# Spectral codomain attention block followed by a gated triangle multiplication in float32

A Trainium2 kernel in raw Bass, and a series of changes to it. Each change is traced through the code, then its result is given.

Five engine blocks each run a two-trip `Fori` over the batch, after a setup in which the vector block builds coefficients and a table that is stored to `kernels_dram`. The image sits in `big1` and `big2`, and `za` and `zb` hold transform coefficients. Four PSUM banks are read by the scalar engine and four by the vector engine. The tensor engine fills a bank and raises `act_full` or `vec_full`, the reader raises `act_done` or `vec_done`, and four priming increments on each of the latter let the first four units open. `set_dve` holds the tensor, scalar and gpsimd blocks until setup is over, and `link` orders dependent instructions inside one engine.

## The inputs

The reference program's inputs, by name, type and shape:

~~~text
x: float32 [2, 128, 128, 128]
L0_conv_norm1_w: float32 [1]
L0_conv_norm1_b: float32 [1]
L0_conv_kqv_wr: float32 [3, 1, 8, 16, 8]
L0_conv_kqv_wi: float32 [3, 1, 8, 16, 8]
L0_conv_kqv_bias: float32 [3, 8]
L0_conv_kqv_sw: float32 [3, 8, 1]
L0_conv_kqv_sb: float32 [3, 8]
L0_conv_p_wr: float32 [8, 1, 32, 16]
L0_conv_p_wi: float32 [8, 1, 32, 16]
L0_conv_p_bias: float32 [1]
L0_conv_p_sw: float32 [1, 8]
L0_conv_p_sb: float32 [1]
L0_conv_attn_norm_w: float32 [1]
L0_conv_attn_norm_b: float32 [1]
L0_conv_norm2_w: float32 [4]
L0_conv_norm2_b: float32 [4]
L0_conv_mix_wr: float32 [2, 4, 4, 32, 16]
L0_conv_mix_wi: float32 [2, 4, 4, 32, 16]
L0_conv_mix_bias: float32 [2, 4]
L0_conv_mix_sw: float32 [2, 4, 4]
L0_conv_mix_sb: float32 [2, 4]
L0_conv_mon_w: float32 [4]
L0_conv_mon_b: float32 [4]
L1_conv_Wa1: float32 [128, 16]
L1_conv_ba1: float32 [16]
L1_conv_Wa2: float32 [128, 16]
L1_conv_ba2: float32 [16]
L1_conv_Wb1: float32 [128, 16]
L1_conv_bb1: float32 [16]
L1_conv_Wb2: float32 [128, 16]
L1_conv_bb2: float32 [16]
L1_conv_ln2_g: float32 [16]
L1_conv_ln2_b: float32 [16]
L1_conv_Wg: float32 [128, 128]
L1_conv_bg: float32 [128]
L1_conv_Wz: float32 [16, 128]
L1_conv_bz: float32 [128]
~~~

## The kernel

This version passes the check below. Parts that the changes do not touch are left out, as marked.

~~~python
from contextlib import ExitStack
import numpy as np
import concourse.bass as bass
from concourse import mybir
F32 = mybir.dt.float32
ALU = mybir.AluOpType
ACT = mybir.ActivationFunctionType
AX = mybir.AxisListType
BATCH = 2
N = 128
HW = N * N
HEADS = 8
KX, KY = 32, 16
CH = 8
TILE = 512
TILES = HW // TILE
C = 16
EPS = 1e-5
L0, L1 = 8.0, float(np.sqrt(128.0))
DC = L0 * L0
KX_ORDER = np.concatenate([np.arange(0, 16), -np.arange(1, 17)])
CONST_PARTS = [("fh", 65), ("fw", 128), ("inv1", 1024), ("inv2", 512), ("f2w", 32), ("f2h", 512),
               ("swap", 128), ("varw", 256), ("ident", 128), ("ones", 128), ("quad", 128), ("rho", 1)]
COL_PARTS = [("n2w", 1), ("n2b", 1), ("monw", 1), ("monb", 1), ("bz", 1), ("bg", 1), ("lng", 1),
             ("lnb", 1), ("kq", 256), ("mix", 512), ("mixrev", 64), ("skip", 256),
             ("wz", 1024), ("wg", 128), ("wab", 64)]
VEC_PARTS = [("sw", 24), ("sb", 24), ("bias", 24), ("psw", 8), ("n1w", 1), ("n1b", 1), ("pbias", 1),
             ("psb", 1), ("anw", 1), ("anb", 1), ("pdc", 8), ("bab", 64), ("mixsb", 256)]
def spans(parts):
    at, out = 0, {}
    for name, n in parts:
        out[name] = slice(at, at + n)
        at += n
    return out, at
CONST, CONST_N = spans(CONST_PARTS)
COL, COL_N = spans(COL_PARTS)
VEC, VEC_N = spans(VEC_PARTS)
def inverse_rows(za, c):
    return za[:, :].rearrange("p (h r k) -> p k r h", r=2, k=KY)[:, 2 * c:2 * c + 2]
class Units:
    def __init__(self, parts):
        self.at, self.n = {}, 0
        for name, n in parts:
            self.at[name] = self.n
            self.n += n
        assert self.n % 4 == 0, self.n
    def __call__(self, name, k=0):
        return self.at[name] + k
AU = Units([("st1", 32), ("st2", 8), ("xft", 8), ("xct", 2), ("pt", 2), ("inv0", 8), ("y", 32),
            ("swap0", 2), ("inv1", 8), ("p1", 40), ("zh", 4), ("swap1", 2), ("inv2", 8), ("p2", 32),
            ("x2t", 32), ("znt", 4), ("g", 32)])
VU = Units([("sum", 1), ("sbc", 1), ("gram", 1), ("sc", 2), ("u", 2), ("fy", 2), ("inv0", 8),
            ("rows", 1), ("var0", 1), ("inv1", 8), ("h1t", 32), ("zh", 4), ("hc", 2), ("var1", 1),
            ("inv2", 8), ("gn2", 1), ("bias", 1), ("ab", 16), ("z", 4), ("fin", 64)])
def gelu_unit(g):
    return AU("p1", g + max(0, (g - 2) // 4))
def zf_unit(k):
    return AU("p1", min(4 * k + 6, 32) + k)
def zz_unit(g):
    return VU("fin", 0 if g == 0 else 2 * g - 1)
def back_unit(g):
    return VU("fin", min(2 * g + 2, 63))
class Signal:
    def __init__(self, nc, ctx, name, per):
        self.sem, self.per = ctx.enter_context(nc.semaphore(name)), per
    def wait(self, eng, b, n):
        eng.wait_ge(self.sem, b * self.per + n)
def bc(ap, axis, n):
    v = ap.unsqueeze(axis)
    shape = list(v.shape)
    shape[axis] = n
    return v.to_broadcast(shape)
DVE_STEPS = 121
POOL_STEPS = 20
def build(nc, x, const, cols, vec, proj, kernels_dram, out):
    ctx = ExitStack()
    with ctx:
        def sb(name, n, parts=N):
            return ctx.enter_context(nc.sbuf_tensor(name, [parts, n], F32))
        def sig(name, per):
            return Signal(nc, ctx, name, per)
        big1, big2 = sb("big1", HW), sb("big2", HW)
        za, zb = sb("za", 4096), sb("zb", 4096)
        cst, col, vc = sb("cst", CONST_N), sb("col", COL_N), sb("vc", VEC_N)
        def K(name):
            return cst[:, CONST[name]]
        def W(name):
            return col[:, COL[name]]
        def B(name):
            return vc[:, VEC[name]]
# ... lines 91 to 97 left out
        def part(n, size=1024):
            return big2[:, 1024 * n:1024 * n + size]
        xcg, xc, xs = part(0), part(1), part(2)
        xct, xst = part(3, 512), part(4, 512)
        rh = [part(5, 512), big2[:, 5632:6144]]
        t2 = [part(6), part(7)]
        sc, prob, pt = part(8), part(9), part(10)
# ... lines 105 to 117 left out
        xr = [za[:, 0:2048], za[:, 2048:4096]]
        h1w = sb("h1w", 4 * TILE)
        s12, mr_bc, root = sb("s12", 256), sb("mr_bc", 256), sb("root", 128)
        fws, gram, sbc, tq, tu = (sb(n, m) for n, m in (("fws", 128), ("gram", 128), ("sbc", 128), ("tq", 128), ("tu", 128)))
        at_, bt, dmat, m1s = (sb(n, 128) for n in ("at", "bt", "dmat", "m1s"))
        diag, crow = sb("diag", 384), sb("crow", 256)
        gs, sm = sb("gs", 128), sb("sm", 64)
        bn = sb("bn", TILES * 6)
        wabs, wgs, nm, bab, wzs = sb("wabs", 64), sb("wgs", 128), sb("nm", 128), sb("bab", 64), sb("wzs", 1024)
        mrt, mit, ccol, wsum = sb("mrt", 32), sb("mit", 32), sb("ccol", 8), sb("wsum", 8)
        pj, crt = big1[0:HEADS, 1024:3202], big1[0:HEADS, 4096:5120]
        banks_a = [ctx.enter_context(nc.psum_tensor(f"bank_a{i}", [N, TILE], F32)) for i in range(4)]
        banks_v = [ctx.enter_context(nc.psum_tensor(f"bank_v{i}", [N, TILE], F32)) for i in range(4)]
        def A(n):
            return banks_a[n % 4]
        def V(n):
            return banks_v[n % 4]
        loaded = sig("loaded", 0)
        set_dve, set_pe, set_crt, set_step = (sig(n, 0) for n in ("set_dve", "set_pe", "set_crt", "set_step"))
        act_full, act_done = sig("act_full", AU.n), sig("act_done", AU.n)
        vec_full, vec_done = sig("vec_full", VU.n), sig("vec_done", VU.n)
        dve_step, pool_step = sig("dve_step", DVE_STEPS), sig("pool_step", POOL_STEPS)
        root_ask, root_got = sig("root_ask", 7), sig("root_got", 9)
        x_in = [sig(f"x_in{j}", 16) for j in range(8)]
        xh_in = [sig(f"xh_in{s}", 64) for s in range(4)]
        squared, square_used = sig("squared", 8), sig("square_used", 8)
        sums_ready, gn_ready, fw_ready, diag_ready = (sig(n, 1) for n in ("sums_ready", "gn_ready", "fw_ready", "diag_ready"))
        gx_ready = sig("gx_ready", 8)
        xf_ready, xc_ready, low_ready = (sig(n, 1) for n in ("xf_ready", "xc_ready", "low_ready"))
        rh_t2, rh_ready, rh_used = sig("rh_t2", 8), sig("rh_ready", 8), sig("rh_used", 6)
        score_ready, exp_ready, prob_ready, bt_ready = (sig(n, 1) for n in ("score_ready", "exp_ready", "prob_ready", "bt_ready"))
        cri_in = [sig(f"cri_in{s}", 64) for s in range(2)]
        wh_t2, wh_ready, wh_used = sig("wh_t2", 8), sig("wh_ready", 8), sig("wh_used", 7)
        rows_ready, poolmix, osq_ready, oc_ready = sig("rows_ready", 1), sig("poolmix", 2), sig("osq_ready", 2), sig("oc_ready", 2)
        coef2_ready, x2_half, scaled, x2_ready, stored = sig("coef2_ready", 1), sig("x2_half", TILES), sig("scaled", TILES), sig("x2_ready", TILES), sig("stored", 128)
        xr_in = [sig(f"xr_in{s}", 64) for s in range(2)]
        gn2_ready, w2_ready, prod_ready, ab_ready = sig("gn2_ready", 1), sig("w2_ready", 1), sig("prod_ready", 16), sig("ab_ready", 16)
        zn_ready = sig("zn_ready", 1)
        block = ctx.enter_context(nc.Block())
        @block.sync
        def _(sync):
            sync.dma_start(cst[:, :], const).then_inc(loaded.sem, 16)
            sync.dma_start(col[:, :], cols).then_inc(loaded.sem, 16)
            sync.dma_start(vc[:, :], vec.to_broadcast([N, VEC_N])).then_inc(loaded.sem, 16)
            sync.dma_start(pj, proj).then_inc(loaded.sem, 16)
            set_crt.wait(sync, 0, 1)
            sync.dma_start(kernels_dram, crt).then_inc(stored.sem, 16)
            with sync.Fori(0, BATCH) as b:
                first = sync.snap(b * N)
                xb = x.rearrange("b t h w -> (b t) h w")[bass.ds(first, N)]
                ob = out.rearrange("b t h w -> (b t) h w")[bass.ds(first, N)]
                stored.wait(sync, b, 16)
                for j in range(16):
                    if j >= 4:
                        act_done.wait(sync, b, AU("st1", 2 * j - 7) + 5)
                    sync.dma_start(xh[j % 4], xb[8 * j:8 * j + 8].rearrange("t h w -> h t w"))\
                        .then_inc(xh_in[j % 4].sem, 16)
                    if j % 2 == 1:
                        k = j // 2
                        sync.dma_start(big1[:, 2048 * k:2048 * k + 2048],
                                       xb[:, 16 * k:16 * k + 16].rearrange("t h w -> t (h w)"))\
                            .then_inc(x_in[k].sem, 16)
                for h in range(HEADS):
                    if h >= 2:
                        wh_ready.wait(sync, b, h - 1)
                        wh_t2.wait(sync, b, h - 1)
                    else:
                        vec_done.wait(sync, b, VU("sc", 1) + 5)
                    sync.dma_start(cri[h % 2], kernels_dram[h:h + 1, :].to_broadcast([N, 1024]))\
                        .then_inc(cri_in[h % 2].sem, 16)
                for j in range(8):
                    if j < 2:
                        vec_full.wait(sync, b, VU("inv2", 7) + 1)
                    else:
                        x2_half.wait(sync, b, 4 * (j - 1))
                    sync.dma_start(xr[j % 2], xb[:, 16 * j:16 * j + 16].rearrange("t h w -> t (h w)"))\
                        .then_inc(xr_in[j % 2].sem, 16)
                for j in range(8):
                    vec_done.wait(sync, b, back_unit(4 * j + 3) + 5)
                    sync.dma_start(ob[:, 16 * j:16 * j + 16].rearrange("t h w -> t (h w)"),
                                   big2[:, 2048 * j:2048 * j + 2048]).then_inc(stored.sem, 16)
            stored.wait(sync, BATCH, 16)
        @block.tensor
        def _(pe):
            mm, tr = nc.tensor.matmul, nc.tensor.transpose
            loaded.wait(pe, 0, 64)
            mm(banks_v[0][:, 0:1], W("wz")[:, 0:N], W("lnb"), start=True, stop=True).then_inc(set_pe.sem, 1)
            set_dve.wait(pe, 0, 1)
            with pe.Fori(0, BATCH) as b:
                def open_a(n):
                    act_done.wait(pe, b, n + 1)
                def open_v(n):
                    vec_done.wait(pe, b, n + 1)
                def a_read(n):
                    act_done.wait(pe, b, n + 5)
                def v_read(n):
                    vec_done.wait(pe, b, n + 5)
                def inverse(k, coef):
                    for c in range(CH):
                        u = c // 2
                        bank = V(VU(f"inv{k}", u)) if c % 2 else A(AU(f"inv{k}", u))
                        (open_v(VU(f"inv{k}", u)) if c % 2 else open_a(AU(f"inv{k}", u)))
                        mm(bank[:, :], coef[:, N * c:N * c + N], inv1[:, 512 * (c > 0):512 * (c > 0) + 512],
                           start=True, stop=True).then_inc(vec_full.sem if c % 2 else act_full.sem, 1)
                    a_read(AU(f"inv{k}", 3))
                    v_read(VU(f"inv{k}", 3))
                    for q in range(8):
# ... lines 225 to 227 left out
                        for j in range(4):
                            g = 4 * q + j
                            last = tr(bank[:, N * j:N * j + N], za[:, N * g:N * g + N], ident)
                        last.then_inc(vec_full.sem if q % 2 else act_full.sem, 1)
                    a_read(AU(f"inv{k}", 7))
                    v_read(VU(f"inv{k}", 7))
                def tile(unit, weights, image, g):
                    open_a(unit)
                    mm(A(unit)[:, :], weights, image[:, TILE * g:TILE * g + TILE], start=True, stop=False)
                    mm(A(unit)[:, :], zb[:, N * g:N * g + N], K("inv2"), start=False, stop=True)\
                        .then_inc(act_full.sem, 1)
                for q in range(16):
# ... lines 240 to 249 left out
                open_v(n)
                mm(V(n)[:, 0:256], ones, s12[:, :], start=True, stop=True).then_inc(vec_full.sem, 1)
                fw_ready.wait(pe, b, 1)
                for u in range(8):
# ... lines 254 to 264 left out
                open_v(n)
                mm(V(n)[:, 0:N], ones, diag[:, 0:N], start=True, stop=True).then_inc(vec_full.sem, 1)
                xf_ready.wait(pe, b, 1)
                for u in range(8):
# ... lines 269 to 276 left out
                for c in range(32):
                    if c % 4 == 0:
                        a_read(AU("xft", c // 4))
                    last = mm(V(n)[:, 0:N], zb[:, N * c:N * c + N], zb[:, N * c:N * c + N], start=c == 0, stop=c == 31)
                last.then_inc(vec_full.sem, 1)
                xc_ready.wait(pe, b, 1)
                for u, src in enumerate((xc, xs)):
# ... lines 284 to 289 left out
                for h in range(HEADS):
# ... lines 291 to 294 left out
                    for c in range(4):
                        last = mm(V(n)[:, N * (h % 4):N * (h % 4) + N], xct[:, N * c:N * c + N],
                                  rh[h % 2][:, N * c:N * c + N], start=c == 0, stop=c == 3)
                    last.then_inc(vec_full.sem if h % 4 == 3 else rh_used.sem, 1)
                prob_ready.wait(pe, b, 1)
                for u in range(2):
# ... lines 301 to 308 left out
                for h in range(HEADS):
# ... lines 310 to 312 left out
                    for c in range(CH):
                        last = mm(V(VU("u", 1 - c // 4))[:, N * (c % 4):N * (c % 4) + N], wh[h % 2][:, N * c:N * c + N],
                                  pt[:, N * h:N * h + N], start=h == 0 and c % 4 == 0,
                                  stop=h == HEADS - 1 and c > 0, skip_group_check=True)
                    last.then_inc(wh_used.sem if h < HEADS - 1 else vec_full.sem, 1)
                bt_ready.wait(pe, b, 1)
                mm(V(VU("u", 1))[:, 0:N], dmat[:, :], at_[:, :], start=False, stop=True,
                   skip_group_check=True).then_inc(vec_full.sem, 1)
                for u in range(2):
                    n = VU("fy", u)
                    open_v(n)
                    for j in range(4):
                        c = 4 * u + j
                        last = mm(V(n)[:, N * j:N * j + N], xcg[:, N * c:N * c + N], bt[:, :], start=True, stop=True)
                    last.then_inc(vec_full.sem, 1)
                v_read(VU("u", 1))
                inverse(0, ul)
# ... lines 330 to 335 left out
                open_v(n)
                mm(V(n)[:, 0:384], ones, diag[:, :], start=True, stop=True).then_inc(vec_full.sem, 1)
                def mix(layer):
                    v_read(VU("hc", 1) if layer else VU("rows"))
# ... lines 340 to 347 left out
                    for c in range(CH):
                        last = mm(V(n)[:, 0:N], varw[:, N * (c > 0):N * (c > 0) + N], osq[:, N * c:N * c + N],
                                  start=c == 0, stop=c == CH - 1)
                    last.then_inc(vec_full.sem, 1)
                    oc_ready.wait(pe, b, layer + 1)
                    inverse(layer + 1, oc)
                varw = K("varw")
                mix(0)
                def turn(g):
                    n = VU("h1t", g)
                    a_read(gelu_unit(g))
                    open_v(n)
                    for j in range(4):
                        at = TILE * g + N * j
                        last = tr(V(n)[:, N * j:N * j + N], big2[:, at:at + N], ident)
                    last.then_inc(vec_full.sem, 1)
                def rows(g):
                    n = zf_unit(g // 4)
                    v_read(VU("h1t", g))
                    if g % 4 == 0:
                        open_a(n)
                    for j in range(4):
                        row = 4 * (g % 4) + j
                        last = mm(A(n)[:, 32 * row:32 * row + 32], h1w[:, TILE * (g % 4) + N * j:TILE * (g % 4) + N * j + N],
                                  K("f2w"), start=True, stop=True)
                    if g % 4 == 3:
                        last.then_inc(act_full.sem, 1)
# ... lines 375 to 381 left out
                for q in range(8):
# ... lines 383 to 388 left out
                    for j in range(4):
                        c = 4 * q + j
                        last = tr(bank[:, N * j:N * j + N], za[:, N * c:N * c + N], ident)
                    last.then_inc(vec_full.sem if q % 2 else act_full.sem, 1)
                a_read(AU("zh", 3))
                v_read(VU("zh", 3))
                for u in range(2):
                    n = VU("hc", u)
                    open_v(n)
                    for j in range(4):
                        c = 4 * u + j
                        for v in range(4):
                            r = 4 * c + v
                            last = mm(V(n)[:, N * j:N * j + N], f2h[:, N * v:N * v + N], zb[:, N * r:N * r + N],
                                      start=v == 0, stop=v == 3)
                    last.then_inc(vec_full.sem, 1)
                mix(1)
                for g in range(TILES):
                    tile(AU("p2", g), W("skip")[:, N:2 * N], big2, g)
                for g in range(TILES):
                    n = AU("x2t", g)
                    x2_ready.wait(pe, b, g + 1)
                    open_a(n)
                    for j in range(4):
# ... lines 413 to 417 left out
                open_v(n)
                mm(V(n)[:, 0:2], K("quad"), sm[:, 40:42], start=True, stop=True).then_inc(vec_full.sem, 1)
                n = VU("bias")
                w2_ready.wait(pe, b, 1)
                open_v(n)
                mm(V(n)[:, 0:64], nm[:, :], wabs[:, :], start=True, stop=True)
                mm(V(n)[:, 64:65], wgs[:, :], nm[:, 0:1], start=True, stop=True).then_inc(vec_full.sem, 1)
                rows_t = big1[:, :].rearrange("p (h t) -> p h t", t=N)
                for u in range(16):
                    n = VU("ab", u)
                    open_v(n)
                    for j in range(16):
                        i = 16 * (u % 8) + j
                        lhs = rows_t[:, :, i] if u < 8 else rows_t[:, i, :]
                        last = mm(V(n)[:, 32 * j:32 * j + 32], lhs, wabs[:, 32 * (u // 8):32 * (u // 8) + 32],
                                  start=True, stop=True)
                    last.then_inc(vec_full.sem, 1)
                ab_ready.wait(pe, b, 16)
                for u in range(4):
                    n = VU("z", u)
                    open_v(n)
                    for j in range(4):
                        c = 4 * u + j
                        last = mm(V(n)[:, N * j:N * j + N], af[:, c, :], bf[:, c, :], start=True, stop=True)
                    last.then_inc(vec_full.sem, 1)
                zn_ready.wait(pe, b, 1)
                for u in range(4):
# ... lines 445 to 451 left out
                def turn_back(g):
                    n = back_unit(g)
                    v_read(zz_unit(g))
                    open_v(n)
                    for j in range(4):
                        last = tr(V(n)[:, N * j:N * j + N], ow[g % 2][:, N * j:N * j + N], ident)
                    last.then_inc(vec_full.sem, 1)
                for g in range(TILES + 1):
                    if g < TILES:
# ... lines 461 to 466 left out
                        for j in range(4):
                            h = 4 * g + j
                            last = mm(V(n)[:, N * j:N * j + N], wzs[:, N * (h % 8):N * (h % 8) + N], znt[:, h // 8, :],
                                      start=True, stop=True)
                        last.then_inc(vec_full.sem, 1)
                    if g >= 1:
                        turn_back(g - 1)
        @block.scalar
        def _(act):
            loaded.wait(act, 0, 64)
            set_dve.wait(act, 0, 1)
            with act.Fori(0, BATCH) as b:
                roots = [0]
                def full(n):
                    act_full.wait(act, b, n + 1)
                def copy(dst, src, scale=None):
                    if scale is None:
                        nc.scalar.activation(dst, src, ACT.Copy).then_inc(act_done.sem, 1)
                    else:
                        nc.scalar.activation(dst, src, ACT.Copy, scale=scale).then_inc(act_done.sem, 1)
                def square_root(n, unit=None):
                    if unit is None:
                        roots[0] += 1
                        root_ask.wait(act, b, roots[0])
                    else:
                        vec_done.wait(act, b, unit + 5)
                    nc.scalar.activation(root[:, 0:n], root[:, 0:n], ACT.Sqrt, bias=sm[:, 63:64])\
                        .then_inc(root_got.sem, 1)
                def inverse(k):
                    for u in range(4):
                        full(AU(f"inv{k}", u))
                        copy(inverse_rows(za, 2 * u), A(AU(f"inv{k}", u))[:, :].rearrange("p (y r h) -> p y r h", y=2, r=2))
                    for u in range(4, 8):
                        full(AU(f"inv{k}", u))
                        q = 2 * (u - 4)
                        copy(zb[:, TILE * q:TILE * q + TILE], A(AU(f"inv{k}", u))[:, :])
# ... lines 503 to 537 left out
                def mix(layer):
                    for u in range(2):
                        full(AU(f"swap{layer}", u))
                        copy(hs[:, TILE * u:TILE * u + TILE], A(AU(f"swap{layer}", u))[:, :])
                    square_root(N, VU(f"var{layer}"))
                    inverse(layer + 1)
                mix(0)
                def row_transforms(k):
                    full(zf_unit(k))
                    copy(za[:, :].rearrange("p (k h) -> p h k", h=N)[:, 16 * k:16 * k + 16, :],
                         A(zf_unit(k))[:, :].rearrange("p (h k) -> p h k", k=32))
                for g in range(TILES):
                    full(gelu_unit(g))
                    nc.scalar.activation(big2[:, TILE * g:TILE * g + TILE], A(gelu_unit(g))[:, :], ACT.Gelu)\
                        .then_inc(act_done.sem, 1)
                    if g >= 5 and (g - 5) % 4 == 0:
                        row_transforms((g - 5) // 4)
# ... lines 555 to 562 left out
                square_root(1)
                coef2_ready.wait(act, b, 1)
                for g in range(TILES + 2):
                    if g < TILES:
                        at = slice(TILE * g, TILE * g + TILE)
                        nc.scalar.activation(big2[:, at], big2[:, at], ACT.Identity, bias=sm[:, 31:32],
                                             scale=sm[:, 30:31]).then_inc(scaled.sem, 1)
                    if g >= 2:
                        n = AU("x2t", g - 2)
# ... lines 572 to 583 left out
                for g in range(TILES):
                    full(AU("g", g))
                    if g >= 2:
                        vec_done.wait(act, b, zz_unit(g - 2) + 5)
                    nc.scalar.activation(gt[g % 2], A(AU("g", g))[:, :], ACT.Sigmoid, bias=sm[:, 50:51])\
                        .then_inc(act_done.sem, 1)
        @block.gpsimd
        def _(pool):
            loaded.wait(pool, 0, 64)
            set_dve.wait(pool, 0, 1)
            tt = nc.gpsimd.tensor_tensor
            with pool.Fori(0, BATCH) as b:
                steps = [0]
                def link(ins):
                    steps[0] += 1
                    ins.then_inc(pool_step.sem, 1)
                    pool_step.wait(pool, b, steps[0])
                def gx(j):
                    v = big1[:, 2048 * j:2048 * j + 2048].rearrange("p (h w) -> p h w", w=N)
                    link(tt(v, v, bc(mr_bc[:, 0:N], 1, 16), ALU.subtract))
                    tt(v, v, bc(mr_bc[:, N:2 * N], 1, 16), ALU.mult).then_inc(gx_ready.sem, 1)
                gn_ready.wait(pool, b, 1)
                act_done.wait(pool, b, AU("st1", 31) + 5)
                for j in range(3):
                    gx(j)
                low_ready.wait(pool, b, 1)
                for h in range(HEADS):
                    if h >= 2:
                        rh_ready.wait(pool, b, h - 1)
                    tt(t2[h % 2][:, 0:512].rearrange("p (c t) -> p c t", t=N), xst.rearrange("p (c t) -> p c t", t=N),
                       bc(mit[:, :].rearrange("p (c h) -> p c h", h=HEADS)[:, :, h], 2, N), ALU.mult)\
                        .then_inc(rh_t2.sem, 1)
                for h in range(HEADS):
                    cri_in[h % 2].wait(pool, b, 16 * (h // 2 + 1))
                    if h >= 2:
                        wh_ready.wait(pool, b, h - 1)
                    elif h == 0:
                        rh_ready.wait(pool, b, HEADS)
                    tt(t2[h % 2].rearrange("p (y r k) -> p y r k", r=2, k=KX), xs.rearrange("p (y r k) -> p y r k", r=2, k=KX),
                       bc(cri[h % 2][:, 512:1024].rearrange("p (y k) -> p y k", k=KX), 2, 2), ALU.mult)\
                        .then_inc(wh_t2.sem, 1)
                for j in range(3, 8):
                    gx(j)
                def mix(layer):
                    w = W("mix")[:, 256 * layer + 128:256 * layer + 256].rearrange("p (c i o) -> p c i o", c=CH, i=4)
                    src = hs.rearrange("p (c g i) -> p c g i", c=CH, i=4)
                    act_done.wait(pool, b, AU(f"swap{layer}", 1) + 5)
                    for i in range(4):
                        dst = (tmpp if i else accp).rearrange("p (c g o) -> p c g o", c=CH, o=4)
                        link(tt(dst, bc(src[:, :, :, i], 3, 4), bc(w[:, :, i, :], 2, 32), ALU.mult))
                        if 0 < i < 3:
                            link(tt(accp, accp, tmpp, ALU.add))
                    tt(accp, accp, tmpp, ALU.add).then_inc(poolmix.sem, 1)
                mix(0)
                mix(1)
                for g in range(TILES):
                    at = slice(TILE * g, TILE * g + TILE)
                    x2_half.wait(pool, b, g + 1)
                    scaled.wait(pool, b, g + 1)
                    tt(big2[:, at], big2[:, at], big1[:, at], ALU.add).then_inc(x2_ready.sem, 1)
                assert steps[0] == POOL_STEPS, ("POOL_STEPS", steps[0])
        @block.vector
        def _(dve):
# ... lines 647 to 649 left out
            def step(ins):
                count[0] += 1
                ins.then_inc(set_step.sem, 1)
                set_step.wait(dve, 0, count[0])
            v.memset(sm[:, 63:64], EPS)
            v.memset(dmat[:, :], 0.0)
# ... lines 656 to 679 left out
            step(tt(mit[:, :], qr, ki, ALU.mult))
            step(tt(gs[:, 0:32], qi, kr, ALU.mult))
            step(tt(mit[:, :], mit[:, :], gs[:, 0:32], ALU.subtract))
            step(ts(mrt[:, :], mrt[:, :], K("rho"), None, ALU.mult))
            step(ts(mit[:, :], mit[:, :], K("rho"), None, ALU.mult))
            step(tt(mrt[0:1, 0:8], mrt[0:1, 0:8], wsum[0:1, :], ALU.add))
            step(tt(gs[0:1, 32:40], cbk[0:1, :], qr[0:1, 0:8], ALU.mult))
            step(ts(mit[0:1, 0:8], gs[0:1, 32:40], -1.0, None, ALU.mult))
            step(tt(mrt[32:33, 0:8], cbk[32:33, :], cbq[32:33, :], ALU.mult))
            step(tt(mit[32:33, 0:8], cbq[32:33, :], kr[32:33, 0:8], ALU.mult))
            step(tt(ccol[:, :], B("pdc"), B("psw"), ALU.add))
            step(tt(ccol[:, :], ccol[:, :], cbv, ALU.mult))
            step(tt(gs[:, 40:41], B("pbias"), B("psb"), ALU.add))
            step(tt(ccol[:, 0:1], ccol[:, 0:1], gs[:, 40:41], ALU.add))
            step(ts(ccol[:, :], ccol[:, :], DC, None, ALU.mult))
            vsum = sm[:, 0:8]
# ... lines 696 to 698 left out
            step(ts(wzs[:, :], W("wz"), W("lng"), None, ALU.mult))
            set_pe.wait(dve, 0, 1)
            step(tt(sm[:, 9:10], banks_v[0][:, 0:1], W("bz"), ALU.add))
            f4 = [pj[:, 512 * i:512 * i + 512] for i in range(4)]
            for i, op in enumerate((ALU.add, ALU.subtract, ALU.add, ALU.subtract)):
                step(tt(f4[i][:, 0:KX], f4[i][:, 0:KX], pj[:, 2048 + 32 * i:2080 + 32 * i], op))
                step(ts(f4[i][:, 0:KX], f4[i][:, 0:KX], 0.5, None, ALU.mult))
            swv8, psw8 = pj[:, 2176:2177], pj[:, 2177:2178]
            cr, ci = crt[:, 0:512], crt[:, 512:1024]
            tmp8, vr8 = big1[0:8, 0:512], big1[0:8, 512:1024]
            step(ts(vr8, f4[2], swv8, None, ALU.add))
            step(tt(cr, f4[0], vr8, ALU.mult))
            step(tt(tmp8, f4[1], f4[3], ALU.mult))
            step(tt(cr, cr, tmp8, ALU.subtract))
            step(stt(cr, f4[2], psw8, cr, ALU.mult, ALU.add))
            step(tt(ci, f4[0], f4[3], ALU.mult))
            step(tt(tmp8, f4[1], vr8, ALU.mult))
            step(tt(ci, ci, tmp8, ALU.add))
            stt(ci, f4[3], psw8, ci, ALU.mult, ALU.add).then_inc(set_crt.sem, 1)
            for i in range(4):
                v.memset(gs[:, 112 + i:113 + i], 0.0).then_inc(act_done.sem, 1)
                v.memset(gs[:, 116 + i:117 + i], 0.0).then_inc(vec_done.sem, 1)
            v.memset(gs[:, 110:111], 0.0).then_inc(set_dve.sem, 1)
            with dve.Fori(0, BATCH) as b:
                steps, roots = [0], [0]
                def link(ins):
                    steps[0] += 1
                    ins.then_inc(dve_step.sem, 1)
                    dve_step.wait(dve, b, steps[0])
                def full(n):
                    vec_full.wait(dve, b, n + 1)
                def a_done(n):
                    act_done.wait(dve, b, n + 5)
                def done(ins):
                    ins.then_inc(vec_done.sem, 1)
                def link_done(ins, n):
                    ins.then_inc(vec_done.sem, 1)
                    vec_done.wait(dve, b, n + 5)
                def inverse_root(dst, n):
                    roots[0] += 1
                    root_got.wait(dve, b, roots[0])
                    link(v.reciprocal(dst, root[:, 0:n]))
                def asked(ins):
                    ins.then_inc(root_ask.sem, 1)
                def inverse(k):
                    for u in range(4):
                        full(VU(f"inv{k}", u))
                        done(v.tensor_copy(inverse_rows(za, 2 * u + 1),
                                           V(VU(f"inv{k}", u))[:, :].rearrange("p (y r h) -> p y r h", y=2, r=2)))
                    for u in range(4, 8):
                        full(VU(f"inv{k}", u))
                        q = 2 * (u - 4) + 1
                        done(v.tensor_copy(zb[:, TILE * q:TILE * q + TILE], V(VU(f"inv{k}", u))[:, :]))
# ... lines 752 to 769 left out
                inverse_root(gs[:, 64:96], 32)
                v.tensor_copy(rstd.rearrange("p (g q) -> p g q", q=4), bc(gs[:, 64:96], 2, 4)).then_inc(gn_ready.sem, 1)
                gn_ready.wait(dve, b, 1)
                link(tt(tq[:, :], mean, ident, ALU.mult))
# ... lines 774 to 802 left out
                def f(a0, a1, b0, b1):
                    return xf[:, a0:a1, b0:b1].rearrange("p a b -> p b a")
# ... lines 805 to 860 left out
                        a_done(AU("pt", 1))
                        link(tt(sc8, tiles4(pt), bc(vsum, 2, N), ALU.mult))
                        link(red(at_[:, :], sc8.rearrange("p h t -> p t h"), AX.X, ALU.add))
                        stt(bt[:, :], at_[:, :], scol, ident, ALU.mult, ALU.add).then_inc(bt_ready.sem, 1)
                for u in range(2):
                    full(VU("u", u))
                    at = slice(512 - 512 * u, 1024 - 512 * u)
                    link_done(v.tensor_copy(ul[:, at], V(VU("u", u))[:, :]), VU("u", u))
                for u in range(2):
                    full(VU("fy", u))
                    at = slice(512 * u, 512 * u + 512)
                    done(tt(fy[:, at], V(VU("fy", u))[:, :], ul[:, at], ALU.add))
                inverse(0)
                def statistics(src, unit):
                    for g in range(TILES):
                        a_done(unit(g))
                        ins = v.bn_stats(bn[:, 6 * g:6 * g + 6], src[:, TILE * g:TILE * g + TILE])
                    link(ins)
                    v.memset(gs[:, 100:101], 0.0)
                    link(v.bn_aggr(sm[:, 18:20], bn[:, :]))
                statistics(big1, lambda g: AU("y", g))
                asked(v.tensor_copy(root[:, 0:1], sm[:, 19:20]))
                inverse_root(sm[:, 28:29], 1)
                ay, by, a0, b0 = sm[:, 28:29], sm[:, 29:30], sm[:, 32:33], sm[:, 33:34]
                link(tt(ay, ay, B("anw"), ALU.mult))
                link(tt(by, ay, sm[:, 18:19], ALU.mult))
                link(tt(by, B("anb"), by, ALU.subtract))
                link(tt(sm[:, 34:35], ay, ay, ALU.mult))
                asked(tt(root[:, 0:1], sm[:, 34:35], sm[:, 19:20], ALU.mult))
                inverse_root(a0, 1)
                link(tt(a0, a0, ay, ALU.mult))
                link(tt(a0, a0, W("n2w"), ALU.mult))
                link(tt(b0, a0, sm[:, 18:19], ALU.mult))
                link(tt(b0, W("n2b"), b0, ALU.subtract))
                link(ts(m1s[:, :], W("skip")[:, 0:N], a0, None, ALU.mult))
                link(ts(sm[:, 35:36], b0, DC, None, ALU.mult))
                link(ts(diag[:, 0:N], ident, a0, None, ALU.mult))
# ... lines 898 to 923 left out
                mix(0)
                for g in range(TILES):
                    full(VU("h1t", g))
                    done(v.tensor_copy(h1w[:, TILE * (g % 4):TILE * (g % 4) + TILE], V(VU("h1t", g))[:, :]))
# ... lines 928 to 933 left out
                mix(1)
                statistics(big2, lambda g: AU("p2", g))
                asked(v.tensor_copy(root[:, 0:1], sm[:, 19:20]))
                a2, b2 = sm[:, 30:31], sm[:, 31:32]
                inverse_root(a2, 1)
                link(tt(a2, a2, W("monw"), ALU.mult))
                link(tt(b2, a2, sm[:, 18:19], ALU.mult))
                link(tt(b2, W("monb"), b2, ALU.subtract))
                tt(b2, b2, by, ALU.add).then_inc(coef2_ready.sem, 1)
                for g in range(TILES + 3):
                    if g < TILES:
                        j, at = g // 4, slice(TILE * g, TILE * g + TILE)
                        if g % 4 == 0:
                            xr_in[j % 2].wait(dve, b, 16 * (j // 2 + 1))
                        stt(big1[:, at], big1[:, at], ay, xr[j % 2][:, TILE * (g % 4):TILE * (g % 4) + TILE],
                            ALU.mult, ALU.add).then_inc(x2_half.sem, 1)
                    if g >= 3:
                        k = g - 3
                        a_done(AU("x2t", k))
                        ins = v.bn_stats(bn[:, 6 * k:6 * k + 6], big1[:, TILE * k:TILE * k + TILE])
                link(ins)
                v.memset(gs[:, 100:101], 0.0)
                link(v.bn_aggr(sm[:, 40:42], bn[:, :]))
                link(tt(sm[:, 42:43], sm[:, 40:41], sm[:, 40:41], ALU.mult))
                tt(sm[:, 41:42], sm[:, 41:42], sm[:, 42:43], ALU.add).then_inc(gn2_ready.sem, 1)
                n = VU("gn2")
                full(n)
                link_done(v.tensor_copy(sm[:, 44:46], V(n)[:, 0:2]), n)
                link(tt(sm[:, 46:47], sm[:, 44:45], sm[:, 44:45], ALU.mult))
                asked(tt(root[:, 0:1], sm[:, 45:46], sm[:, 46:47], ALU.subtract))
                inverse_root(sm[:, 47:48], 1)
                link(ts(wabs[:, :], W("wab"), sm[:, 47:48], None, ALU.mult))
                link(ts(wgs[:, :], W("wg"), sm[:, 47:48], None, ALU.mult))
                ts(nm[:, :], ones, sm[:, 44:45], -1.0, ALU.mult, ALU.mult).then_inc(w2_ready.sem, 1)
                n = VU("bias")
                full(n)
                link(tt(sm[:, 50:51], V(n)[:, 64:65], W("bg"), ALU.add))
                link_done(tt(bab[:, :], V(n)[:, 0:64], B("bab"), ALU.add), n)
                for u in range(16):
                    n = VU("ab", u)
# ... lines 974 to 1005 left out
def constants():
    n, k31, ky = np.arange(N), np.arange(1, 32), np.arange(KY)
    def cos(k):
        return np.cos(2 * np.pi * (np.outer(n, np.atleast_1d(k)) % N) / N)
    def sin(k):
        return np.sin(2 * np.pi * (np.outer(n, np.atleast_1d(k)) % N) / N)
# ... lines 1012 to 1047 left out
    t["rho"] = np.tile(np.where(KX_ORDER == 0, 1.0, 0.5), 4)[:, None]
    return np.concatenate([t[name].reshape(N, size) for name, size in CONST_PARTS], 1).astype(np.float32)
def on_modes(w):
    m1, m2 = w.shape[-2:]
    out = np.zeros((2,) + w.shape[:-2] + (KY, KX), w.dtype)
    for i, k in enumerate(KX_ORDER):
        for r, q in enumerate((k, -k)):
            if -(m1 // 2) <= q < m1 // 2:
                out[r][..., :m2, i] = w[..., q % m1, :]
    return out
def chunked(w):
    v = np.stack([w, w], -2)
    return np.moveaxis(v.reshape(w.shape[:-2] + (CH, N)), (-1, -2), (0, 1))
def lay_out(i):
# ... lines 1062 to 1065 left out
    def put(name, a):
        cols[:, COL[name]] = a.reshape(N, -1)
    for name, a in (("n2w", "norm2_w"), ("n2b", "norm2_b"), ("monw", "mon_w"), ("monb", "mon_b")):
        put(name, np.tile(l0[a], N // 4))
    put("bz", l1["bz"])
    put("bg", l1["bg"])
    put("lng", np.tile(l1["ln2_g"], N // C))
    put("lnb", np.tile(l1["ln2_b"], N // C))
# ... lines 1074 to 1089 left out
    vec = {"sw": l0["kqv_sw"], "sb": l0["kqv_sb"], "bias": l0["kqv_bias"], "psw": l0["p_sw"], "n1w": l0["norm1_w"],
           "n1b": l0["norm1_b"], "pbias": l0["p_bias"], "psb": l0["p_sb"], "anw": l0["attn_norm_w"],
           "anb": l0["attn_norm_b"], "pdc": l0["p_wr"][:, 0, 0, 0],
           "bab": np.concatenate([l1[k] for k in ("ba1", "ba2", "bb1", "bb2")]), "mixsb": np.tile(l0["mix_sb"], (1, N // 4))}
# ... lines 1094 to 1098 left out
def kernel(**inputs):
    import concourse.bacc as bacc
    from concourse.bass_utils import run_bass_kernel_spmd as run
    nc = bacc.Bacc("TRN2", target_bir_lowering=False, num_devices=1)
    cols, vec, proj = lay_out(inputs)
    arrays = {"x": np.ascontiguousarray(inputs["x"]), "const": constants(), "cols": cols, "vec": vec, "proj": proj}
    aps = [nc.dram_tensor(k, a.shape, F32, kind="ExternalInput").ap() for k, a in arrays.items()]
    tables = nc.dram_tensor("head_tables", (HEADS, 1024), F32, kind="Internal").ap()
    out = nc.dram_tensor("out", (BATCH, N, N, N), F32, kind="ExternalOutput").ap()
    build(nc, *aps, tables, out)
    return run(nc, [arrays], core_ids=[0]).results[0]["out"]
~~~

## The check

Each version is built for the chip and then run in the instruction-level simulator with its race detector on. The run must end, and the outputs must be finite and agree with the reference within bounds. A version can fail by a data race (a PSUM bank conflict among them), a semaphore race, a deadlock, NaN or inf, wrong values, a read of memory that it has not written, or a refusal by the build. The simulator fills memory that was never written with NaN and refuses most reads of bytes that still belong to an earlier tile.

## Change 1, to the kernel above

~~~diff
--- before.py
+++ after.py
@@ -876,7 +876,6 @@
                         a_done(unit(g))
                         ins = v.bn_stats(bn[:, 6 * g:6 * g + 6], src[:, TILE * g:TILE * g + TILE])
                     link(ins)
-                    v.memset(gs[:, 100:101], 0.0)
                     link(v.bn_aggr(sm[:, 18:20], bn[:, :]))
                 statistics(big1, lambda g: AU("y", g))
                 asked(v.tensor_copy(root[:, 0:1], sm[:, 19:20]))
@@ -952,7 +951,6 @@
                         a_done(AU("x2t", k))
                         ins = v.bn_stats(bn[:, 6 * k:6 * k + 6], big1[:, TILE * k:TILE * k + TILE])
                 link(ins)
-                v.memset(gs[:, 100:101], 0.0)
                 link(v.bn_aggr(sm[:, 40:42], bn[:, :]))
                 link(tt(sm[:, 42:43], sm[:, 40:41], sm[:, 40:41], ALU.mult))
                 tt(sm[:, 41:42], sm[:, 41:42], sm[:, 42:43], ALU.add).then_inc(gn2_ready.sem, 1)
~~~

The change deletes the two unlinked `memset` calls on `gs[:, 100:101]` that stand between the last linked `bn_stats` and the `bn_aggr` that follows it. Two things are to be checked: whether every `bn_stats` write to `bn` has landed when `bn_aggr` reads `bn`, and whether no later instruction needs the value or the `dve_step` count that the `memset` calls supplied.

`statistics` issues 32 `bn_stats` calls, each writing six columns of `bn`. `link(ins)` puts a `dve_step` increment on the last one and waits for it before `bn_aggr` reads all 192 columns. In the second place `ins` is, after trip 34, the call with `k` equal to 31, and the same `link(ins)` follows. The Trainium skill's VectorE page says that a semaphore, or one intervening vector instruction, removes a stale read on that engine, and its PSUM page calls the queue strict FIFO. Calls 0 to 30 have later calls and the wait behind them, and call 31 has the wait on its own completion. All of `bn` has landed without the `memset`.

Both deleted calls write `gs[:, 100:101]` and carry no `then_inc`. `steps[0]` grows only inside `link`, so the increments on `dve_step` and the waits for it keep their numbers. The printed reads of `gs` take columns within 0:41 and 64:96, and none takes column 100. `sm[:, 18:20]` and `sm[:, 40:42]` are still linked before use.

Verdict: it passes the check.

Result: the version passed the check.

## Change 2, to the kernel above

~~~diff
--- before.py
+++ after.py
@@ -133,7 +133,7 @@
         def V(n):
             return banks_v[n % 4]
         loaded = sig("loaded", 0)
-        set_dve, set_pe, set_crt, set_step = (sig(n, 0) for n in ("set_dve", "set_pe", "set_crt", "set_step"))
+        set_dve, set_pe, set_crt, crt_out, set_step = (sig(n, 0) for n in ("set_dve", "set_pe", "set_crt", "crt_out", "set_step"))
         act_full, act_done = sig("act_full", AU.n), sig("act_done", AU.n)
         vec_full, vec_done = sig("vec_full", VU.n), sig("vec_done", VU.n)
         dve_step, pool_step = sig("dve_step", DVE_STEPS), sig("pool_step", POOL_STEPS)
@@ -149,7 +149,7 @@
         cri_in = [sig(f"cri_in{s}", 64) for s in range(2)]
         wh_t2, wh_ready, wh_used = sig("wh_t2", 8), sig("wh_ready", 8), sig("wh_used", 7)
         rows_ready, poolmix, osq_ready, oc_ready = sig("rows_ready", 1), sig("poolmix", 2), sig("osq_ready", 2), sig("oc_ready", 2)
-        coef2_ready, x2_half, scaled, x2_ready, stored = sig("coef2_ready", 1), sig("x2_half", TILES), sig("scaled", TILES), sig("x2_ready", TILES), sig("stored", 128)
+        coef2_ready, x2_half, scaled, x2_ready, x2_stored = sig("coef2_ready", 1), sig("x2_half", TILES), sig("scaled", TILES), sig("x2_ready", TILES), sig("x2_stored", 128)
         xr_in = [sig(f"xr_in{s}", 64) for s in range(2)]
         gn2_ready, w2_ready, prod_ready, ab_ready = sig("gn2_ready", 1), sig("w2_ready", 1), sig("prod_ready", 16), sig("ab_ready", 16)
         zn_ready = sig("zn_ready", 1)
@@ -161,12 +161,13 @@
             sync.dma_start(vc[:, :], vec.to_broadcast([N, VEC_N])).then_inc(loaded.sem, 16)
             sync.dma_start(pj, proj).then_inc(loaded.sem, 16)
             set_crt.wait(sync, 0, 1)
-            sync.dma_start(kernels_dram, crt).then_inc(stored.sem, 16)
+            sync.dma_start(kernels_dram, crt).then_inc(crt_out.sem, 16)
+            crt_out.wait(sync, 0, 16)
             with sync.Fori(0, BATCH) as b:
                 first = sync.snap(b * N)
                 xb = x.rearrange("b t h w -> (b t) h w")[bass.ds(first, N)]
                 ob = out.rearrange("b t h w -> (b t) h w")[bass.ds(first, N)]
-                stored.wait(sync, b, 16)
+                x2_stored.wait(sync, b, 0)
                 for j in range(16):
                     if j >= 4:
                         act_done.wait(sync, b, AU("st1", 2 * j - 7) + 5)
@@ -195,8 +196,8 @@
                 for j in range(8):
                     vec_done.wait(sync, b, back_unit(4 * j + 3) + 5)
                     sync.dma_start(ob[:, 16 * j:16 * j + 16].rearrange("t h w -> t (h w)"),
-                                   big2[:, 2048 * j:2048 * j + 2048]).then_inc(stored.sem, 16)
-            stored.wait(sync, BATCH, 16)
+                                   big2[:, 2048 * j:2048 * j + 2048]).then_inc(x2_stored.sem, 16)
+            x2_stored.wait(sync, BATCH, 0)
         @block.tensor
         def _(pe):
             mm, tr = nc.tensor.matmul, nc.tensor.transpose
@@ -715,10 +716,10 @@
             step(tt(tmp8, f4[1], vr8, ALU.mult))
             step(tt(ci, ci, tmp8, ALU.add))
             stt(ci, f4[3], psw8, ci, ALU.mult, ALU.add).then_inc(set_crt.sem, 1)
+            v.memset(gs[:, 110:111], 0.0).then_inc(set_dve.sem, 1)
             for i in range(4):
                 v.memset(gs[:, 112 + i:113 + i], 0.0).then_inc(act_done.sem, 1)
                 v.memset(gs[:, 116 + i:117 + i], 0.0).then_inc(vec_done.sem, 1)
-            v.memset(gs[:, 110:111], 0.0).then_inc(set_dve.sem, 1)
             with dve.Fori(0, BATCH) as b:
                 steps, roots = [0], [0]
                 def link(ins):
~~~

The change splits `stored` into `crt_out` and `x2_stored`, and moves the `set_dve` increment ahead of the eight priming increments. Two things are to be checked: whether the priming increments of `act_done` are ordered against the scalar engine's increments and the waits on that semaphore, and whether the `crt_out` and `x2_stored` waits cover the same transfers as the `stored` waits did.

`open_a(n)` makes the tensor engine wait for `act_done` at `n + 1`, and the scalar block adds 1 per unit after `full(n)`. `st1` starts at unit 0. `set_dve` now rises before any of the four `act_done` priming increments, so the tensor and scalar loops may start while the vector engine is still priming. The first priming increment opens unit 0; the tensor engine fills it, and the scalar engine reads it and increments `act_done`. Nothing orders that increment against priming increments two to four. The wait of unit 1, for 2, can therefore be met by the second priming increment or by the scalar engine's first, which is a semaphore race. The reuse of the banks would still be safe: priming adds four at most, so each threshold still implies the same bank reads.

`crt_out` gets 16 from one store and is waited for at 16. `x2_stored` gets eight times 16 per trip and is waited for at 0, 128 and finally 256. These cover the transfers that `stored` covered at 16, 144 and 272. The version fails at the priming.

Verdict: it fails with a semaphore race.

Result: the version failed with a semaphore race.

~~~text
SemaphoreRace: Activation (I-3674) increments semaphore 107:act_done from 4 to 5 and is not ordered after PE (I-355)'s wait for it >= 2, which can be met by DVE (I-5436) (incremented it to 2) and also by this update: on hardware the wait may pass after either.
~~~

## Change 3, to the kernel above

~~~diff
--- before.py
+++ after.py
@@ -133,7 +133,7 @@
         def V(n):
             return banks_v[n % 4]
         loaded = sig("loaded", 0)
-        set_dve, set_pe, set_crt, set_step = (sig(n, 0) for n in ("set_dve", "set_pe", "set_crt", "set_step"))
+        set_dve, set_pe, set_crt, crt_out, set_step = (sig(n, 0) for n in ("set_dve", "set_pe", "set_crt", "crt_out", "set_step"))
         act_full, act_done = sig("act_full", AU.n), sig("act_done", AU.n)
         vec_full, vec_done = sig("vec_full", VU.n), sig("vec_done", VU.n)
         dve_step, pool_step = sig("dve_step", DVE_STEPS), sig("pool_step", POOL_STEPS)
@@ -149,7 +149,7 @@
         cri_in = [sig(f"cri_in{s}", 64) for s in range(2)]
         wh_t2, wh_ready, wh_used = sig("wh_t2", 8), sig("wh_ready", 8), sig("wh_used", 7)
         rows_ready, poolmix, osq_ready, oc_ready = sig("rows_ready", 1), sig("poolmix", 2), sig("osq_ready", 2), sig("oc_ready", 2)
-        coef2_ready, x2_half, scaled, x2_ready, stored = sig("coef2_ready", 1), sig("x2_half", TILES), sig("scaled", TILES), sig("x2_ready", TILES), sig("stored", 128)
+        coef2_ready, x2_half, scaled, x2_ready, x2_stored = sig("coef2_ready", 1), sig("x2_half", TILES), sig("scaled", TILES), sig("x2_ready", TILES), sig("x2_stored", 128)
         xr_in = [sig(f"xr_in{s}", 64) for s in range(2)]
         gn2_ready, w2_ready, prod_ready, ab_ready = sig("gn2_ready", 1), sig("w2_ready", 1), sig("prod_ready", 16), sig("ab_ready", 16)
         zn_ready = sig("zn_ready", 1)
@@ -161,12 +161,13 @@
             sync.dma_start(vc[:, :], vec.to_broadcast([N, VEC_N])).then_inc(loaded.sem, 16)
             sync.dma_start(pj, proj).then_inc(loaded.sem, 16)
             set_crt.wait(sync, 0, 1)
-            sync.dma_start(kernels_dram, crt).then_inc(stored.sem, 16)
+            sync.dma_start(kernels_dram, crt).then_inc(crt_out.sem, 16)
+            crt_out.wait(sync, 0, 16)
             with sync.Fori(0, BATCH) as b:
                 first = sync.snap(b * N)
                 xb = x.rearrange("b t h w -> (b t) h w")[bass.ds(first, N)]
                 ob = out.rearrange("b t h w -> (b t) h w")[bass.ds(first, N)]
-                stored.wait(sync, b, 16)
+                x2_stored.wait(sync, b, 0)
                 for j in range(16):
                     if j >= 4:
                         act_done.wait(sync, b, AU("st1", 2 * j - 7) + 5)
@@ -195,8 +196,8 @@
                 for j in range(8):
                     vec_done.wait(sync, b, back_unit(4 * j + 3) + 5)
                     sync.dma_start(ob[:, 16 * j:16 * j + 16].rearrange("t h w -> t (h w)"),
-                                   big2[:, 2048 * j:2048 * j + 2048]).then_inc(stored.sem, 16)
-            stored.wait(sync, BATCH, 16)
+                                   big2[:, 2048 * j:2048 * j + 2048]).then_inc(x2_stored.sem, 16)
+            x2_stored.wait(sync, BATCH, 0)
         @block.tensor
         def _(pe):
             mm, tr = nc.tensor.matmul, nc.tensor.transpose
~~~

The change gives the `kernels_dram` store its own semaphore, `crt_out`, waited on before the loop, and counts the output stores from zero on `x2_stored`. Two things are to be checked: whether the `crt_out` wait puts the `kernels_dram` store before every later access to `crt` and `kernels_dram`, and whether each `x2_stored` threshold equals the increments of all output stores issued before it.

The store reads `crt`, which is `big1[0:HEADS, 4096:5120]`, after `set_crt.wait(sync, 0, 1)`, and adds 16 to `crt_out`. The next line, `crt_out.wait(sync, 0, 16)`, stands before the `Fori`. The load that overwrites `crt` (`k` equal to 2, columns 4096 to 6143) and the `cri` loads that read `kernels_dram` are both issued by the sync block inside the loop. The Trainium skill's DMA page says that the full 16 means all data has landed. Nothing else adds to `crt_out`, so the store is complete before either access is issued.

`x2_stored` counts 128 per trip, and the eight output stores of a trip add 8 times 16, which is 128. `x2_stored.wait(sync, b, 0)` asks for 0 in trip 0, when no output store exists, and for 128 in trip 1, which needs all eight stores of trip 0. The last wait asks for 256, the sum of all sixteen. The old thresholds of 16, 144 and 272 each held the 16 of the table store, and that part is now on `crt_out`.

Verdict: it passes the check.

Result: the version passed the check.

## Change 4, to the kernel above

~~~diff
--- before.py
+++ after.py
@@ -187,7 +187,8 @@
                         .then_inc(cri_in[h % 2].sem, 16)
                 for j in range(8):
                     if j < 2:
-                        vec_full.wait(sync, b, VU("inv2", 7) + 1)
+                        act_done.wait(sync, b, AU("inv2", 7) + 5)
+                        vec_done.wait(sync, b, VU("inv2", 7) + 5)
                     else:
                         x2_half.wait(sync, b, 4 * (j - 1))
                     sync.dma_start(xr[j % 2], xb[:, 16 * j:16 * j + 16].rearrange("t h w -> t (h w)"))\
~~~

The change makes the first two `xr` loads wait on `act_done` and `vec_done` for unit 7 of `inv2` instead of on `vec_full`. Two things are to be checked: whether the new counts imply that every access to `za` in `inverse(2, oc)` has finished before the loads overwrite it, and whether both counts are reached without any work that depends on these loads.

`xr` is the two halves of `za`. In `inverse(2, oc)` the copies of units 0 to 3 write `za`; the tensor engine waits for them through `a_read` and `v_read`, then transposes 32 chunks of `za` in eight groups. The groups go alternately to scalar and vector banks, and the copies of units 4 to 7 move them to `zb`. `AU("inv2", 7)` is 155 and `VU("inv2", 7)` is 73, so the waits ask for 160 and 78 in trip 0: four priming increments plus units 0 to 155, and plus units 0 to 73. Each unit 7 copy starts after `full` on its transposes. When both counts stand, the last reads of `za` on either side are over, and `za` is free.

On the vector side `mix(1)` precedes the loop that waits for `xr_in`, and that loop raises `x2_half`, not `vec_done`; the next unit there is 74, `gn2`, behind it. On the scalar side unit 155 precedes the `p2` and `x2t` units. The sync block has already issued its image and `cri` loads. Neither count needs an `xr` load.

Verdict: it passes the check.

Result: the version passed the check.
